# A change to a kernel

A Trainium2 kernel in raw Bass. Each change is traced through the code before it is run; then its result is given, and at the end why.

## The inputs

From the reference program:

~~~python
kernel_name = 'mk_gnn_preln_d4_gnn_r8_d6eeb2'
~~~

The reference program's inputs, by name, type and shape:

~~~text
x: float32 [1250, 512]
src: int32 [21250]
dst: int32 [21250]
edge_attr_128: float32 [21250, 128]
edge_weight: float32 [21250]
edge_weight1: float32 [21250, 1]
L0_gnn_W_self: float32 [512, 512]
L0_gnn_W_neigh: float32 [512, 512]
L0_gnn_bias: float32 [512]
L0_gnn_gamma: float32 [512]
L0_gnn_beta: float32 [512]
L1_gnn_W1: float32 [512, 256]
L1_gnn_b1: float32 [256]
L1_gnn_W2: float32 [256, 512]
L1_gnn_b2: float32 [512]
L2_gnn_W1: float32 [512, 640]
L2_gnn_b1: float32 [512]
L2_gnn_W2: float32 [512, 512]
L2_gnn_b2: float32 [512]
L2_gnn_W_ih: float32 [1536, 512]
L2_gnn_W_hh: float32 [1536, 512]
L2_gnn_b_ih: float32 [1536]
L2_gnn_b_hh: float32 [1536]
L2_gnn_gamma: float32 [512]
L2_gnn_beta: float32 [512]
L2_gnn_run_mean: float32 [512]
L2_gnn_run_var: float32 [512]
L3_gnn_W: float32 [512, 512]
L3_gnn_b: float32 [512]
~~~

## The kernel

This version passes the check below. Parts that the changes do not touch are left out, as marked.

~~~python
from contextlib import ExitStack
from itertools import islice
import concourse.bass as bass
from concourse import mybir
ACT = mybir.ActivationFunctionType
ALU = mybir.AluOpType
AX = mybir.AxisListType
F32 = mybir.dt.float32
F32R = mybir.dt.float32r
BF16 = mybir.dt.bfloat16
I32 = mybir.dt.int32
N = 1250
# ... lines 13 to 16 left out
ROW = 17
TR = 7
TE = TR * ROW
# ... lines 20 to 29 left out
class Engine:
    def __init__(self, sem):
        self.sem, self.n, self.ops, self.seen = sem, 0, [], {}
    def wait(self, *after):
        for t in after:
# ... lines 35 to 40 left out
            if self.seen.get(sem.name, 0) < value:
                self.seen[sem.name] = value
                self.ops.append(lambda e, sem=sem, value=value: e.wait_ge(sem, value))
    def do(self, fn, *after):
        self.wait(*after)
        self.n += 1
        self.ops.append(lambda e: fn(e).then_inc(self.sem, 1))
        return (self.sem, self.n)
    def quiet(self, fn, *after):
        self.wait(*after)
        self.ops.append(fn)
    def last(self):
        return (self.sem, self.n)
    def flag(self, cell, *after):
# ... lines 55 to 58 left out
        self.ops.append(fn)
    def note(self):
        self.n += 1
        self.ops.append(lambda e: e.sem_inc(self.sem, 1))
        return (self.sem, self.n)
    def branch(self, fn):
# ... lines 65 to 67 left out
        self.ops.append(op)
# ... lines 69 to 71 left out
class Slot:
    def __init__(self, sem):
        self.sem, self.n = sem, 0
    def load(self, eng, out, in_, *after):
        eng.wait(*after)
        self.n += 16
        eng.ops.append(lambda e: e.dma_start(out, in_).then_inc(self.sem, 16))
# ... lines 79 to 97 left out
def gnn(nc, io, out):
# ... lines 99 to 108 left out
    pe, act, dve, pool, sp = (Engine(sem(n)) for n in ("s_pe", "s_act", "s_dve", "s_pool", "s_sp"))
# ... lines 110 to 130 left out
    OC = const("oc", [128, 320], BF16)
    RC = const("rc", [128, 320], BF16)
    P_WP = off
    WP = const("wp", [128, 6, 320], BF16)
# ... lines 135 to 169 left out
    P_Y = P_HI + 51200
# ... lines 171 to 184 left out
    TMP = [sb(f"tmp{i}", [128, 3, TE], F32, P_Y + 5760 + 1440 * i) for i in range(6)]
    TPI = [sb(f"tpi{i}", [128, 3, TE], I32, P_Y + 14400 + 1440 * i) for i in range(2)]
    WR = sb("wr", [128, 2, 128], F32, P_Y + 17280)
# ... lines 188 to 195 left out
    TWF = [sb(f"twf{i}", [128, 2, TE], F32, P_W1 + 3520 + 960 * i) for i in range(2)]
# ... lines 197 to 248 left out
    GW_ = [[[sb(f"gw{i}{p}{mat}", [128, 4, 384], F32R, at + 6144 * ((0, 1), (3, 2))[p][mat]) for mat in range(2)] for p in range(2)] for i, at in enumerate((P_W, P_HI + 20480))]
# ... lines 250 to 260 left out
    PS = ctx.enter_context(nc.psum_tensor("PS", [128, 4096], F32))
    def bank(b, n=1):
# ... lines 263 to 267 left out
        pool.do(lambda e, t=t: e.memset(t[:, :, :], 1.0))
    c_nh = pool.do(lambda e: e.memset(NHALF[:, :], -0.5))
    for t in (ONE_B, ONE_F, DR):
        pool.do(lambda e, t=t: e.memset(t[:, :], 1.0))
# ... lines 272 to 302 left out
    act.quiet(lambda e: e.activation(WARM[:, :], NHALF[:1, :1], ACT.Copy), c_nh)
    t_st = [{} for _ in range(5)]
    t_ln = [{} for _ in range(5)]
    def lnstat(l, b, src, *after):
        n = rows(b)
        t = dve.do(lambda e: e.bn_stats(ST[l][:n, b, :], src), *after)
        yield
        t_st[l][b] = dve.do(lambda e: e.bn_aggr(MV[l][:n, b, :], ST[l][:n, b, :]), t, c_ms)
        yield
    def rsqrt(v, y, *after):
        n, k = v.shape
        return pool.do(lambda e: e.tensor_tensor(y, v, NHALF[:n, :k], ALU.pow), c_nh, *after)
    def row_starts():
        t_last = dve.do(lambda e: e.tensor_copy(LASTF[:125, :], LR[:125, :, 2 * ROW - 1]), l_lr)
        yield
        for i in range(NB):
            t = dve.do(lambda e, i=i: e.tensor_scalar(CMP[:125, i, :], TH[:125, :], LASTF[:125, i:i + 1], None, ALU.is_gt), t_last, c_th)
            yield
        t_cmp.append(t)
    def ln0_stats(bs):
        b0, b1 = bs[0], bs[-1] + 1
        for b in bs:
            yield from lnstat(0, b, X[:rows(b), b, :], l_x[b])
        t = dve.do(lambda e: e.tensor_scalar(V0[:, b0:b1], MV[0][:, b0:b1, 1], 1e-5, None, ALU.add), t_st[0][b1 - 1])
        yield
        r = rsqrt(V0[:, b0:b1], RSTD[:, b0:b1], t)
        t = dve.do(lambda e: e.scalar_tensor_tensor(NMR[0][:, b0:b1], MV[0][:, b0:b1, 0], -1.0, RSTD[:, b0:b1], ALU.mult, ALU.mult), r)
        yield
        for b in bs:
            t_ln[0][b] = t
    t_cmp = []
    weave(ln0_stats((0,)), row_starts())
    weave(ln0_stats((1,)))
    t_cmp = t_cmp[0]
    t_h, t_tr, t_hth, t_htl, t_sg, t_sgm, t_s, t_gh, t_gl = ({} for _ in range(9))
    t_wh = [[None] * 4, [None] * 4]
    t_wl = [[None] * 4, [None] * 4]
    def wsplit(m, k):
        t_wh[m][k] = act.do(lambda e: e.activation(WSN[m][0][:, k, :], WRAW[m][:, k, :], ACT.Copy), l_w[m][k])
        t_wl[m][k] = dve.do(lambda e: e.tensor_tensor(WSN[m][1][:, k, :], WRAW[m][:, k, :], WSN[m][0][:, k, :].bitcast(F32), ALU.subtract), t_wh[m][k])
    def norm_relu(l, b, src, scale, *after):
        n = rows(b)
        h = H3[b % 3] if l == 4 else H[b % 2]
        t_h[l, b] = act.do(lambda e: e.activation(h[:n, :], src, ACT.Relu, bias=NMR[l][:n, b:b + 1], scale=scale[:n, :]), *after)
    def trans(l, b, ps, *after):
        n = rows(b)
        h = H3[b % 3] if l == 4 else H[b % 2]
        for k in range(4):
            fn = lambda e, k=k: e.transpose(ps[:, 128 * k:128 * k + n], h[:n, 128 * k:128 * (k + 1)], IDENT[:n, :n])
            if k < 3:
                pe.quiet(fn, t_h[l, b], c_id, *after)
            else:
                t_tr[l, b] = pe.do(fn)
    def ht_hi(l, b, ps, hi, *after):
        n = rows(b)
        src = ps.rearrange("p (k n) -> p k n", k=4)[:, :, :n]
        t_hth[l, b] = act.do(lambda e: e.activation(hi[:, :, :n], src, ACT.Copy), t_tr[l, b], *after)
    def ht_lo(l, b, ps, hi, lo, *after):
        n = rows(b)
        src = ps.rearrange("p (k n) -> p k n", k=4)[:, :, :n]
        t_htl[l, b] = dve.do(lambda e: e.tensor_tensor(lo[:, :, :n], src, hi[:, :, :n].bitcast(F32), ALU.subtract), t_hth[l, b], *after)
    def sg(b, m):
        n = rows(b)
        ps = bank(2 + 2 * m + b % 2)[:n, :]
        mm = [(k, p, w) for k in range(4) for p, w in ((0, 0), (0, 1), (1, 0))]
        for x, (k, p, w) in enumerate(mm):
            fn = lambda e, k=k, p=p, w=w, x=x: e.matmul(ps, HT[b % 2][p][:, k, :n], WSN[m][w][:, k, :], start=(x == 0), stop=(x == 11))
            pe.wait((t_htl if p else t_hth)[0, b], (t_wl if w else t_wh)[m][k])
            if x == 0:
                pe.wait(t_gh.get(b - 2), t_gl.get(b - 2) if m else t_s.get(b - 2))
            if x < 11:
                pe.quiet(fn)
            else:
                t_sg[b] = t_sgm[b, m] = pe.do(fn)
    def g_hi(b):
        n = rows(b)
        t_gh[b] = act.do(lambda e: e.activation(G[0][:n, b, :], bank(4 + b % 2)[:n, :], ACT.Copy), t_sg[b])
    def s_add(b):
        n = rows(b)
        t_s[b] = dve.do(lambda e: e.tensor_tensor(X[:n, b, :], bank(2 + b % 2)[:n, :], BROW[:n, :], ALU.add), t_sgm[b, 0], l_br, t_h[0, b])
        yield
    def g_lo(b):
# ... lines 385 to 393 stand in the diff
    wsplit(0, 2)
    wsplit(0, 3)
    weave(ln0_stats((2, 3)))
    for g in range(3):
        for i in range(NB):
            pe.quiet(lambda e, i=i, g=g: e.matmul(bank(6)[:GW[g], g:g + 1], CMP[:125, i, 125 * g:125 * g + GW[g]], ONE_B[:125, :],
                                                  start=(i == 0), stop=(i == NB - 1)), t_cmp, c_ms)
    for i in range(NB):
        fn = lambda e, i=i: e.matmul(bank(6)[:1, 8:18], ONE_B[:125, :], CMP[:125, i, NW:], start=(i == 0), stop=(i == NB - 1))
        if i < NB - 1:
            pe.quiet(fn)
        else:
            t_cnt = pe.do(fn)
    norm_relu(0, 1, X[:128, 1, :], RSTD[:, 1:2], t_ln[0][1])
    trans(0, 1, bank(1))
    for g0, g1, n in ((0, 2, 125), (2, 3, GN[2])):
        t_idx = dve.do(lambda e, g0=g0, g1=g1, n=n: e.tensor_scalar(IDX[:n, g0:g1], bank(6)[:n, g0:g1], float(N - TR), 2.0 * ROW, ALU.min, ALU.mult), t_cnt)
    t_offs = dve.do(lambda e: e.tensor_scalar(OFFF[:, :], bank(6)[:1, 8:18], float(ROW), float(E - LCAP), ALU.mult, ALU.min), t_cnt)
    t_offs = dve.do(lambda e: e.tensor_copy(OFFS[:, :], OFFF[:, :]), t_offs)
    l_gi = [None] * 3
    l_gf = [None] * 3
    for g in range(3):
        for t, src, lst, name in ((GI, io["ei"], l_gi, "gi"), (GF, io["ef"], l_gf, "gf")):
            s = slot(f"{name}{g}")
            pool.wait(t_idx)
            s.n += 16
            pool.ops.append(lambda e, g=g, t=t, src=src, s=s: e.indirect_dma_start(
                t[:GN[g], g, :, :].rearrange("p j c -> p (j c)"), None, src.rearrange("r a (c o) -> (r a c) o", o=1),
                bass.IndirectOffsetOnAxis(ap=IDX[:GN[g], g:g + 1], axis=0)).then_inc(s.sem, 16))
            lst[g] = (s.sem, s.n)
    sp.wait(t_offs)
    s_mi = slot("mi")
    for b in range(NB):
        h, r = divmod(b, 5)
        s_mi.n += 32
        def fn(e, b=b, h=h, r=r):
            v = e.value_load(OFFS[0:1, b:b + 1], min_val=0, max_val=E - LCAP)
            for a in range(2):
                e.dma_start(MI[LT * r:LT * (r + 1), h, a, :], io["sd"][a:a + 1, bass.ds(v, LCAP)].rearrange("a (j p) -> (a j) p", p=128)).then_inc(s_mi.sem, 16)
        sp.ops.append(fn)
    l_mi = (s_mi.sem, s_mi.n)
    t_codes = {}
    t_ct = {}
    t_cd = []
    t_pre = {}
    def codes(g):
        n = GN[g]
        src = GI[:n, g, :, 0:ROW]
        dst = GI[:n, g, :, ROW:2 * ROW]
        v = lambda t: t[:n, g, :].rearrange("p (j c) -> p j c", c=ROW)
        dl, u, m, q4, rc, oc = TMP
        qi, pi = TPI
        tw = TWF[g % 2]
        w = [act.do(lambda e, a=a: e.activation(tw[:n, a, :].rearrange("p (j c) -> p j c", c=ROW), GF[:n, g, :, ROW * a:ROW * (a + 1)], ACT.Copy),
                    l_gf[g], t_ct.get(g - 2), t_codes.get(g - 2)) for a in range(2)]
        a = dve.do(lambda e: e.tensor_scalar(v(dl), dst, WCOL[:n, g:g + 1], -1.5, ALU.subtract, ALU.add), l_gi[g], c_io)
        yield
        b = dve.do(lambda e: e.tensor_scalar(v(qi), src, 7, 2, ALU.logical_shift_right, ALU.logical_shift_left))
        yield
        c = dve.do(lambda e: e.tensor_scalar(v(pi), src, 127, None, ALU.bitwise_and))
        yield
        f = dve.do(lambda e: e.tensor_tensor(v(u), v(dl), v(dl), ALU.mult), a)
        yield
        b = dve.do(lambda e: e.tensor_copy(v(q4), v(qi)), b)
        yield
        c = dve.do(lambda e: e.tensor_copy(v(oc), v(pi)), c)
        yield
        b = dve.do(lambda e: e.tensor_tensor(v(rc), v(dl), v(q4), ALU.add), b)
        yield
        d = dve.do(lambda e: e.tensor_scalar(v(m), v(u), 4.0, 1024.0, ALU.is_gt, ALU.mult), f)
        yield
        d = dve.do(lambda e: e.scalar_tensor_tensor(v(rc), v(rc), 1.5, v(m), ALU.add, ALU.add), b, d)
        yield
        f = dve.do(lambda e: e.tensor_scalar(u[:n, g, :], u[:n, g, :], 4.0, 0.0, ALU.is_lt, ALU.add, accum_out=CNT[:n, g:g + 1]), d, c_ms)
        yield
        for x in range(4):
            f = dve.do(lambda e, x=x: e.tensor_scalar(m[:n, g, :], dl[:n, g, :], x - 1.5, 0.0, ALU.is_equal, ALU.add, accum_out=CDEG[:n, g, 0, x:x + 1]), f, d)
            yield
            f = dve.do(lambda e, x=x: e.tensor_tensor_reduce(q4[:n, g, :], m[:n, g, :], tw[:n, 0, :], 1.0, 0.0, ALU.mult, ALU.add, accum_out=CDEG[:n, g, 1, x:x + 1]), f, w)
            yield
        t_cd.append(f)
        t_codes[g] = [f]
        t_pre[g] = [c, d, w]
    def codes_trans(g):
        n = GN[g]
        oc, rc, tw, ps = TMP[5], TMP[4], TWF[g % 2], bank(6 + g % 2)
        free = [t_cnt, t_offs, t_idx] if g == 0 else ([] if g == 1 else t_codes[0])
        for k, t in enumerate((oc[:n, g, :], rc[:n, g, :], tw[:n, 0, :], tw[:n, 1, :])):
            fn = lambda e, k=k, t=t: e.transpose(ps[:TE, 128 * k:128 * k + n], t, IDENT[:n, :n])
            if k < 3:
                pe.quiet(fn, t_pre[g], c_id, free)
            else:
                t_ct[g] = pe.do(fn)
    def codes_evac(g):
# ... lines 488 to 501 stand in the diff
        y = dve.do(lambda e: e.tensor_tensor(WP[:TE, 4:6, cols], WR[:TE, :, :n], WP[:TE, 2:4, cols], ALU.subtract), y)
        yield
        t_codes[g].append(y)
    t_c2 = {}
    def codes2():
        t_c2["m"] = dve.do(lambda e: e.tensor_copy(MF[:90, :, :, :], MI[:90, :, :, :]), l_mi)
        yield
    def codes2_trans():
        a = t_c2["m"]
        for a2 in range(2):
            for h in range(2):
                fn = lambda e, a2=a2, h=h: e.transpose(bank(7)[:, 256 * a2 + 90 * h:256 * a2 + 90 * h + 90], MF[:90, h, a2, :], IDENT[:90, :90])
                if (a2, h) == (1, 1):
                    t_c2["t"] = pe.do(fn, a, t_codes[1])
                else:
                    pe.quiet(fn, a, t_codes[1])
    def codes2_evac():
        ps = bank(7)
        x = dve.do(lambda e: e.tensor_copy(SIDX[:, :], ps[:, 0:180]), t_c2["t"])
        yield
        y = dve.do(lambda e: e.tensor_tensor(DLF[:, :], ps[:, 256:436], TBASE[:, :], ALU.subtract), t_c2["t"], c_io)
        yield
        z = dve.do(lambda e: e.tensor_copy(SDL[:, :], DLF[:, :]), y)
        yield
        u = dve.do(lambda e: e.tensor_tensor(DLF[:, :], DLF[:, :], DLF[:, :], ALU.mult), z)
        yield
        u = dve.do(lambda e: e.tensor_scalar(DLF[:, :], DLF[:, :], 62.5 * 62.5, 0.0, ALU.is_lt, ALU.add, accum_out=CNT[:, 3:4]), u)
        yield
        t_c2["c"] = [u, x, y, z]
    def flag():
        c = dve.do(lambda e: e.tensor_reduce(CNT[:, 4:5], CNT[:, 0:3], AX.X, ALU.add), t_codes[2], c_ms)
        p = pe.do(lambda e: e.matmul(bank(7)[:1, 500:502], ONE_F[:, :], CNT[:, 3:5], start=True, stop=True), t_c2["c"], c)
        yield
        f = dve.do(lambda e: e.tensor_scalar(CNT[0:1, 5:7], bank(7)[:1, 500:502], float(E), None, ALU.not_equal), p)
        yield
        f = dve.do(lambda e: e.tensor_tensor(CNT[0:1, 7:8], CNT[0:1, 5:6], CNT[0:1, 6:7], ALU.max), f)
        yield
        t_c2["flag"] = dve.do(lambda e: e.tensor_copy(FLAG[:, :], CNT[0:1, 7:8]), f)
        yield
    degd = nc.dram_tensor("deg_scratch", [2, 128 * NB], F32).ap()
    t_deg = {}
    def degrees():
        for g in range(3):
            l = slot("degd").load(sp, degd[:, 0:4 * NW].rearrange("m (w l) -> w m l", l=4)[125 * g:125 * g + GN[g]], CDEG[:GN[g], g, :, :], t_cd)
        for m in range(2):
            slot("deg").load(sp, DR[NB * m:NB * m + 9, :], degd[m, 0:1152].rearrange("(b p) -> b p", p=128), l, c_ms)
            t_deg["l"] = slot("deg").load(sp, DR[NB * m + 9:NB * m + 10, 0:N - 1152], degd[m:m + 1, 1152:N])
    def degrees_evac():
        t = pe.do(lambda e: e.transpose(bank(0)[:, 0:2 * NB], DR[:, :], IDENT[:2 * NB, :2 * NB]), t_deg["l"], t_hth[0, 8], t_htl[0, 8])
        t_deg["l"] = dve.do(lambda e: e.tensor_copy(DEG[:, :, :], bank(0)[:, 0:2 * NB].rearrange("p (m b) -> p m b", m=2)), t)
        yield
    def dinv1():
        c, w = DEG[:, 0, :], DEG[:, 1, :]
        t = dve.do(lambda e: e.tensor_scalar(RDEG[:, :], c, 1.0, None, ALU.max), t_deg["l"])
        yield
        a = dve.do(lambda e: e.tensor_scalar(w, w, 1.0, None, ALU.add), t_deg["l"])
        yield
        t_deg["r"] = dve.do(lambda e: e.reciprocal(RDEG[:, :], RDEG[:, :]), t)
        yield
        m = dve.do(lambda e: e.tensor_scalar(DMASK[:, :], w, 0.0, None, ALU.is_gt), a)
        yield
        a = dve.do(lambda e: e.tensor_tensor(DTMP[:, :], w, DMASK[:, :], ALU.mult), m)
        yield
        a = dve.do(lambda e: e.tensor_tensor(DTMP[:, :], DTMP[:, :], DMASK[:, :], ALU.subtract), a)
        yield
        a = dve.do(lambda e: e.tensor_scalar(DTMP[:, :], DTMP[:, :], 1.0, None, ALU.add), a)
        yield
        t_deg["p"] = rsqrt(DTMP[:, :], DINV[:, :], a)
    def dinv2():
        t_deg["d"] = dve.do(lambda e: e.tensor_tensor(DINV[:, :], DINV[:, :], DMASK[:, :], ALU.mult), t_deg["p"])
        yield
        yield
    def batch(i, k):
        w0 = 32 * i + 4 * k
        return w0 // 4, w0, min(4, NW - w0)
    NK = [8] * (NB - 1) + [7]
    quarters = [[(i, k) for k in (2 * q, 2 * q + 1) if k < NK[i]] for i in range(NB) for q in range(4)]
    t_oh = {}
    t_build = {}
    def onehots(i, k):
# ... lines 582 to 585 left out
        need = t_codes[min(2, (w0 + nw - 1) // 125)]
        a = dve.do(lambda e: e.tensor_tensor(r[:TE, :, 0, :nw], IO_R[:TE, :, :nw], RC[:TE, sl].unsqueeze(1).to_broadcast([TE, 40, nw]), ALU.is_equal), free, need, c_io)
        yield
        b = dve.do(lambda e: e.tensor_tensor(o[:TE, :, :nw], IO_O[:TE, :, :nw], OC[:TE, sl].unsqueeze(1).to_broadcast([TE, 128, nw]), ALU.is_equal), free)
        yield
        eng = pool if k in (0, 3, 6) else dve
        c = eng.do(lambda e: e.tensor_tensor(r[:TE, :, 1:7, :nw], r[:TE, :, 0:1, :nw].to_broadcast([TE, 40, 6, nw]),
                                             WP[:TE, :, sl].unsqueeze(1).to_broadcast([TE, 40, 6, nw]), ALU.mult), a, free, need)
# ... lines 594 to 604 left out
    def build(i, k):
        x, w0, nw = batch(i, k)
        o, r = OH[x % 4], RR[x % 4]
        ps = pair(x)[:, 512 * (x % 2):512 * (x % 2 + 1)]
        pe.wait(t_oh[x], t_ev.get(pair_before(x)))
        if x == 0:
            pe.wait(t_c2["flag"], t_codes[2])
        if x == 2 * FIRST:
            pe.wait(t_gh[9], t_gl[9], t_gh[8], t_gl[8])
        for j in range(nw):
            c = 128 * j
            for n, (lo, hi, k0, k1) in enumerate(((0, 120, 0, 3), (40, 120, 3, 5), (40, 120, 5, 7))):
                fn = lambda e, j=j, lo=c + lo, hi=c + hi, k0=k0, k1=k1, n=n: e.matmul(
                    ps[:, lo:hi], o[:TE, :, j], r[:TE, :, k0:k1, j].rearrange("p a k -> p k a"), start=(n == 0), stop=(n == 2))
# ... lines 619 to 622 left out
    def evac(i, k):
# ... lines 624 to 628 left out
        for m, (dst, after) in enumerate(((C[i % 2][:, :, :], [t_prw.get(i - 2)]),
# ... lines 630 to 633 left out
            t_ev[x] = act.do(lambda e, d=d, s=s: e.activation(d, s, ACT.Copy), t_build[x], *after)
# ... lines 635 to 652 left out
    def no_codes(e):
        e.memset(RC[:, :], 2000.0).then_inc(q_v, 1)
# ... lines 655 to 690 left out
    def general1_dve(e):
# ... lines 692 to 694 left out
        for m in range(3):
            chain_ops(e, q_v, lambda e: e.memset(SB[:, :], 0.0))
            with e.Fori(0, NB):
                e.memset(SQ[:, :, :], 0.0).then_inc(q_oh, 1)
                with e.Fori(0, SN):
                    got(e, q_ld, 32 if m == 0 else 48)
                    w = SWF[:, 2:3] if m == 0 else SWT[:, 0:1]
                    chain_ops(
# ... lines 703 to 706 left out
                        lambda e: e.tensor_tensor(SWT[:, 1:2], SDI[:, 1, 0:1], SB[:SE, :], ALU.subtract),
# ... lines 708 to 716 left out
                for ps, cols in acc(128 * NB):
                    chain_ops(e, q_v, lambda e: e.tensor_copy(flat[:, cols], ps))
# ... lines 719 to 737 left out
    def general1_pe(e):
        flat = SQ[:, :, :].rearrange("p q d -> p (q d)")
        def spread(start, stop):
            got(e, q_oh, 1)
            for ps, cols in acc(128 * NB):
                t = e.matmul(ps, SO[:, :], flat[:, cols], start=start, stop=stop)
# ... lines 744 to 767 left out
    for k in range(4):
        wsplit(1, k)
# ... lines 770 to 805 left out
    def w1_split():
        l_w1 = slot("w1raw").load(sp, W1RAW[:, :, :], io["L1_W1"].rearrange("(k p) o -> p k o", p=128), t_codes[2], t_c2["c"])
        t_w1.append(act.do(lambda e: e.activation(W1P[0][:, :, :], W1RAW[:, :, :], ACT.Copy), l_w1))
        t_w1.append(pool.do(lambda e: e.tensor_tensor(W1P[1][:, :, :], W1RAW[:, :, :], W1P[0][:, :, :].bitcast(F32), ALU.subtract), t_w1[0]))
# ... lines 810 to 862 left out
        ps = bank(2 + i % 2)
# ... lines 864 to 910 left out
        ps = bank(1)[:n, 0:HID]
# ... lines 912 to 922 left out
    def y_hi(j):
        n = rows(j)
        t_yh[j] = act.do(lambda e: e.activation(Y[0][:n, j, :], bank(1)[:n, 0:HID], ACT.Copy, scale=DINV[:n, j:j + 1]), t_y[j], t_deg["d"])
    def y_lo(j):
        n = rows(j)
        t_yl[j] = dve.do(lambda e: e.scalar_tensor_tensor(Y[1][:n, j, :], bank(1)[:n, 0:HID], DINV[:n, j:j + 1], Y[0][:n, j, :].bitcast(F32), ALU.mult, ALU.subtract), t_yh[j])
# ... lines 929 to 941 left out
    for s, batches in enumerate(quarters):
# ... lines 943 to 956 left out
        if q == 0 and i >= 2:
            other.append(l0_sum(i - 2))
        if q == 1 and i >= 2:
            other.append(rstd(1, i - 2))
        if q == 1 and i >= 1:
            add_beta(i - 1)
        if q == 2 and i >= 2:
            other.append(l0_norm(i - 2))
        if q == 2 and i >= 3:
            other.append(lo2(i - 3))
        if q == 3 and i >= 2:
            other.append(rstd(2, i - 2))
# ... lines 969 to 971 left out
        if q == 0 and i >= 4:
            other.append(y_lo(i - 4))
# ... lines 974 to 983 left out
    def a_hi(d):
        t_ah[d] = act.do(lambda e: e.activation(AHI[:, d, :, :], AW[:, d, :, :], ACT.Copy), t_self[d], t_all[d], t_ms9, t_prw[NB - 2 if d == NB - 2 else NB - 1])
    def a_lo(d, eng):
        t_al[d] = eng.do(lambda e: e.tensor_tensor(ALO[:, d, :, :], AW[:, d, :, :], AHI[:, d, :, :].bitcast(F32), ALU.subtract), t_ah[d])
# ... lines 988 to 992 left out
        ps = bank(2 + d // 2)[:n, HID * (d % 2):HID * (d % 2 + 1)]
# ... lines 994 to 1002 left out
    def conv1(d):
# ... lines 1004 to 1010 left out
        t_xh[d] = act.do(lambda e: e.activation(X1S[0][:n, d, :], XF[i][:n, :], ACT.Copy), t, l_st[8], l_st[9], built)
        t_xl[d] = dve.do(lambda e: e.tensor_tensor(X1S[1][:n, d, :], XF[i][:n, :], X1S[0][:n, d, :].bitcast(F32), ALU.subtract), t_xh[d])
# ... lines 1013 to 1087 left out
    t_pk = dve.do(lambda e: e.tensor_tensor(PK[:, 12:16], PV[:, 28:32], PK[:, 12:16], ALU.subtract), t)
    t_w2p = [act.do(lambda e: e.activation(W2P[0][:, :, :], W2RAW[:, :, :], ACT.Copy), l_w2, t_y[8], t_y[9])]
    t_w2p.append(pool.do(lambda e: e.tensor_tensor(W2P[1][:, :, :], W2RAW[:, :, :], W2P[0][:, :, :].bitcast(F32), ALU.subtract), t_w2p[0]))
# ... lines 1091 to 1117 left out
    def p2_hi(c):
        for f, h, _, ps in p2_parts(c):
            t_agh[c, f] = act.do(lambda e, h=h, ps=ps: e.activation(h, ps, ACT.Copy), t_p2[c, f], t_p1[9])
    def p2_lo(c):
        for f, h, l, ps in p2_parts(c):
            t_agl[c, f] = dve.do(lambda e, h=h, l=l, ps=ps: e.tensor_tensor(l, ps, h.bitcast(F32), ALU.subtract), t_agh[c, f], t_p1[9])
# ... lines 1124 to 1127 left out
        ps = bank(4 + b % 2)[:n, :]
# ... lines 1129 to 1176 left out
        ps = bank(b % 2)
# ... lines 1178 to 1182 left out
    def p_prod(b):
        n = rows(b)
        ps = bank(6 + b % 2)[:n, :]
# ... lines 1186 to 1192 left out
        t_pb[b] = act.do(lambda e: e.activation(PB[b % 2][:n, :], ps, ACT.Copy), t_p[b], l_pd.get(b - 2), p2)
# ... lines 1194 to 1228 left out
    def va_split(k):
        t_va[0].append(act.do(lambda e: e.activation(VA[0][:, k, :], VARAW[:, k, :], ACT.Copy), l_va, p2))
        t_va[1].append(pool.do(lambda e: e.tensor_tensor(VA[1][:, k, :], VARAW[:, k, :], VA[0][:, k, :].bitcast(F32), ALU.subtract), t_va[0][k]))
# ... lines 1232 to 1235 left out
    t_v1 = t_v1 + [act.do(lambda e: e.activation(V1K[:, :], V1S[:, :], ACT.Copy), l_v1, p2)]
    t_v1.append(dve.do(lambda e: e.tensor_tensor(V1K[32:33, :], V1S[32:33, :], V1K[32:33, :].bitcast(F32), ALU.subtract), t_v1[-1]))
    t_vb = [act.do(lambda e: e.activation(VB[0][:, :], VBRAW[:, :], ACT.Copy), l_vb, p2)]
    t_vb.append(pool.do(lambda e: e.tensor_tensor(VB[1][:, :], VBRAW[:, :], VB[0][:, :].bitcast(F32), ALU.subtract), t_vb[0]))
# ... lines 1240 to 1249 left out
    def k_rows():
# ... lines 1251 to 1257 left out
        t_k.append(dve.do(lambda e: e.tensor_tensor(DK[64:65, :N], DKS[64:65, :N], DK[64:65, :N].bitcast(F32), ALU.subtract), a))
        yield
        t_k.append(dve.do(lambda e: e.tensor_tensor(B2K[32:33, :], B2S[32:33, :], B2K[32:33, :].bitcast(F32), ALU.subtract), b))
        yield
    def v2_split(k):
        t_v2[0].append(act.do(lambda e: e.activation(V2[0][:, k, :], V2RAW[:, k, :], ACT.Copy), l_v2, t_k))
        t_v2[1].append(pool.do(lambda e: e.tensor_tensor(V2[1][:, k, :], V2RAW[:, k, :], V2[0][:, k, :].bitcast(F32), ALU.subtract), t_v2[0][k]))
# ... lines 1265 to 1268 left out
    def load_ea(c):
# ... lines 1270 to 1278 left out
        sp.ops.append(fn)
        l_ea[c] = (s.sem, s.n)
    def ea_split(u):
        raw = EAR[u // 3 % 3][:, 2 * (u % 3):2 * (u % 3) + 2, :]
        hi, lo = EA[u % 4]
        t_ea[u] = act.do(lambda e: e.activation(hi[:, :, :], raw, ACT.Copy), l_ea[u // 3], t_z.get(u - 4), p2)
        t_eal[u] = (pool if u % 2 == 0 else dve).do(lambda e: e.tensor_tensor(lo[:, :, :], raw, hi[:, :, :].bitcast(F32), ALU.subtract), t_ea[u])
# ... lines 1286 to 1298 left out
    def gather(u):
        i, before = zslot(u)
# ... lines 1301 to 1305 left out
        for h in range(2):
            s.n += 16
            pool.ops.append(lambda e, h=h: e.indirect_dma_start(
# ... lines 1309 to 1326 left out
    def z_add(u):
        z = ZP[zslot(u)[0]][:, :, :].rearrange("p h n -> p (h n)")
        if added(u):
            t_zp[u] = act.do(lambda e: e.activation(z, zbank(u), ACT.Copy), t_z[u], t_zl.get(zslot(u)[1]), t_tr[3, 8], t_tr[3, 9], t_hadd[8], t_hadd[9], t_vb, t_v1, t_ss[9], [l_pd[8], l_pd[9]] if u < 8 else None)
# ... lines 1331 to 1335 left out
    def z_lo(k):
        u = order[k]
        t_zl[u] = dve.do(lambda e: e.scalar_tensor_tensor(ZSL[k % 2][:, :, :], ZP[zslot(u)[0]][:, :, :], 0.0, ZSH[k % 3][:, :, :].bitcast(F32), ALU.max, ALU.subtract),
# ... lines 1339 to 1343 left out
        ps = bank(4 + b % 2)[:LB, :]
# ... lines 1345 to 1360 left out
    def t_out(b):
        t_ts[b] = act.do(lambda e: e.activation(TS[b % 2][:LB, :], bank(4 + b % 2)[:LB, :], ACT.Copy), t_scb[b], t_tt.get(b - 2), t_p[9])
# ... lines 1363 to 1365 left out
        ps = bank(4 + b % 2)
# ... lines 1367 to 1372 left out
    def tt_hi(b):
        hi = TT[0][:, :, LB * (b % 2):LB * (b % 2 + 1)]
        t_tth[b] = act.do(lambda e: e.activation(hi, tview(b), ACT.Copy), t_tt[b], t_ag.get(b // 2 - 1), t_tpad)
    def tt_lo(b):
        hi, lo = (TT[p][:, :, LB * (b % 2):LB * (b % 2 + 1)] for p in range(2))
        t_ttl[b] = dve.do(lambda e: e.tensor_tensor(lo, tview(b), hi.bitcast(F32), ALU.subtract), t_tth[b], t_ag.get(b // 2 - 1))
        yield
    def agg(j, m):
        ps = bank(6 + m // 2)[:, 256 * (m % 2):256 * (m % 2 + 1)]
# ... lines 1382 to 1391 left out
    def agg_hi(j):
        src = bank(6, 2).rearrange("p (m n) -> p m n", m=4)[:, :, :2 * LB]
        dst = AGT[0][:, :, 2 * LB * j:2 * LB * (j + 1)]
        t_agth[j] = act.do(lambda e: e.activation(dst, src, ACT.Copy), t_ag[j], t_apad)
    def agg_lo(j):
        src = bank(6, 2).rearrange("p (m n) -> p m n", m=4)[:, :, :2 * LB]
        dst, hi = (AGT[p][:, :, 2 * LB * j:2 * LB * (j + 1)] for p in (1, 0))
        t_agtl[j] = dve.do(lambda e: e.tensor_tensor(dst, src, hi.bitcast(F32), ALU.subtract), t_agth[j], t_apad)
# ... lines 1400 to 1411 left out
    def gw_split(m, *pieces):
        t_gwh.setdefault(m, {}), t_gwl.setdefault(m, {})
        for i in pieces or range(8):
# ... lines 1415 to 1425 left out
            t_gwh[m][i] = act.do(lambda e, raw=raw, h=h: e.activation(h, raw, ACT.Copy), l_gw[m] if m else l_gw[0][i], after)
            eng = pool if m or mat else dve
            t_gwl[m][i] = eng.do(lambda e, raw=raw, h=h, l=l: e.tensor_tensor(l, raw, h.bitcast(F32), ALU.subtract), t_gwh[m][i], after)
# ... lines 1429 to 1464 left out
    def gru(m, c):
# ... lines 1466 to 1470 left out
        after = [t_gd[q], t_gt[q]] if q else [t_sc[NU - 1], t_z[NU - 1], t_v2, list(t_gwh[0].values()), list(t_gwl[0].values())]
# ... lines 1472 to 1479 left out
        t = dve.do(lambda e: e.tensor_tensor(DD, HH, T, ALU.subtract), t_gn[m, c], t_hh[m, c], after)
# ... lines 1481 to 1498 left out
        ps = bank(4 * ((3 * m + c) % 2))
# ... lines 1500 to 1550 left out
    def general2_dve(e):
# ... lines 1552 to 1555 left out
        for g in range(2):
            e.memset(UO[:, :, :], 0.0).then_inc(q_oh, 1)
            with e.Fori(0, SN):
                got(e, q_z, 1)
                chain_ops(
# ... lines 1561 to 1563 left out
                    lambda e: e.tensor_scalar(UF[:, 0:1], UI[:, 1:2], float(62 + 5 * LB * g), None, ALU.subtract),
# ... lines 1565 to 1618 left out
    def consume(k):
        nonlocal rows_made, l_x3
        at = lambda x, *fns: later.setdefault(k + x, []).extend(fns)
# ... lines 1622 to 1624 left out
        if 0 <= v < NU and scatter(v):
            b = order[v] // UB
            at(1, lambda: t_out(b), lambda: fix_t(b))
            at(3, lambda: t_trans(b))
            at(4, lambda: tt_hi(b))
            at(5, lambda: weave(tt_lo(b)))
            if b % 2:
                for m in range(4):
                    at(6 + m, lambda m=m: agg(b // 2, m))
                at(10, lambda: agg_hi(b // 2))
                at(11, lambda: weave(agg_lo(b // 2)))
# ... lines 1636 to 1679 left out
    def w3_split():
        l_w3 = slot("w3raw").load(sp, W3RAW[:, :, :], io["L3_WT"].rearrange("(k p) o -> p k o", p=128), list(t_gwh[3].values()), list(t_gwl[3].values()))
        for k in range(4):
            t_w3[0].append(act.do(lambda e, k=k: e.activation(W3[0][:, k, :], W3RAW[:, k, :], ACT.Copy), l_w3, t_gate[2, 2, 3]))
            t_w3[1].append(pool.do(lambda e, k=k: e.tensor_tensor(W3[1][:, k, :], W3RAW[:, k, :], W3[0][:, k, :].bitcast(F32), ALU.subtract), t_w3[0][k], t_gate[2, 2, 3]))
# ... lines 1685 to 1687 left out
    def a1_split(b):
        n = rows(b)
        t_a1h[b] = act.do(lambda e: e.activation(A1[b % 2][0][:, :, :n], A1R[b % 2][:, :, :n], ACT.Copy), l_a1[b], t_o.get(b - 2), t_gate[3, 2, 3])
        t_a1l[b] = pool.do(lambda e: e.tensor_tensor(A1[b % 2][1][:, :, :n], A1R[b % 2][:, :, :n], A1[b % 2][0][:, :, :n].bitcast(F32), ALU.subtract), t_a1h[b], t_o.get(b - 2))
# ... lines 1692 to 1709 left out
        ps = bank(1 + b % 2)
# ... lines 1711 to 1714 left out
    def g3_prod(b):
        n = rows(b)
        ps = bank(3 * (b % 2))[:n, :]
# ... lines 1718 to 1728 left out
        t_g3h[b] = act.do(lambda e: e.activation(G3[0][:n, b, :], ps, ACT.Copy), t_g3[b], t_gate[3, c, 3], t_hh[3, c])
        t_g3l[b] = dve.do(lambda e: e.tensor_tensor(G3[1][:n, b, :], ps, G3[0][:n, b, :].bitcast(F32), ALU.subtract), t_g3h[b])
    def o_prod(b):
        n = rows(b)
        ps = bank(4 + b % 2)[:n, :]
# ... lines 1734 to 1841 left out
~~~

## The check

Each version is built for the chip and then run in the instruction-level simulator with its race detector on. The run must end, and the outputs must be finite and agree with the reference within bounds. A version can fail by a data race, a semaphore race, a deadlock, NaN or inf, wrong values, a read of memory that it has not written, or a refusal by the build. The simulator fills memory that was never written with NaN and refuses most reads of bytes that still belong to an earlier tile.

## Change 1, to the kernel above

~~~diff
--- before.py
+++ after.py
@@ -385,9 +385,9 @@
         n = rows(b)
         t_gl[b] = dve.do(lambda e: e.tensor_tensor(G[1][:n, b, :], bank(4 + b % 2)[:n, :], G[0][:n, b, :].bitcast(F32), ALU.subtract), t_gh[b])
         yield
-    wsplit(0, 0)
     norm_relu(0, 0, X[:128, 0, :], RSTD[:, 0:1], t_ln[0][0])
     trans(0, 0, bank(0))
+    wsplit(0, 0)
     wsplit(0, 1)
     ht_hi(0, 0, bank(0), HT[0][0])
     ht_lo(0, 0, bank(0), HT[0][0], HT[0][1])
@@ -488,14 +488,11 @@
         n = GN[g]
         ps = bank(6 + g % 2)
         cols = slice(125 * g, 125 * g + n)
-        dve.do(lambda e: e.tensor_copy(OC[:TE, cols], ps[:TE, 0:n]), t_ct[g])
-        yield
-        dve.do(lambda e: e.tensor_copy(RC[:TE, cols], ps[:TE, 128:128 + n]))
-        yield
+        for t, at in ((OC, 0), (RC, 128)):
+            t_codes[g].append(act.do(lambda e, t=t, at=at: e.activation(t[:TE, cols], ps[:TE, at:at + n], ACT.Copy), t_ct[g]))
         wps = ps[:TE, 256:512].rearrange("p (a n) -> p a n", a=2)[:, :, :n]
-        y = dve.do(lambda e: e.tensor_copy(WP[:TE, 0:2, cols], wps))
-        yield
-        y = dve.do(lambda e: e.tensor_tensor(WR[:TE, :, :n], wps, WP[:TE, 0:2, cols], ALU.subtract), y)
+        y = act.do(lambda e: e.activation(WP[:TE, 0:2, cols], wps, ACT.Copy))
+        y = dve.do(lambda e: e.tensor_tensor(WR[:TE, :, :n], wps, WP[:TE, 0:2, cols], ALU.subtract), y, t_codes.get(g - 1))
         yield
         y = dve.do(lambda e: e.tensor_copy(WP[:TE, 2:4, cols], WR[:TE, :, :n]), y)
         yield
~~~

### Trace

1. The diff, in order.
 - Hunk 1: `wsplit(0, 0)` moves behind `norm_relu(0, 0, ...)` and `trans(0, 0, bank(0))`. It touches WSN[0][0..1][:, 0], WRAW[0], H[0], bank 0, s_act and s_dve counts.
 - Hunk 2a: the evacuations of OC and RC from bank 6+g%2 move from DVE to ACT; their tokens join `t_codes[g]`.
 - Hunk 2b: the WP[0:2] evacuation moves to ACT, with no explicit wait.
 - Hunk 2c: the WR subtract stays on DVE, waits for y (now an ACT token) and gains `t_codes.get(g - 1)`.

2. Hunk 1. `wsplit` needs `l_w[m][k]` and then `t_wh[m][k]`; neither comes from `norm_relu`. `norm_relu` waits for `t_ln[0][0]`, a DVE token behind pool's RSTD and the X load. Did it rely on anything the ACT half of `wsplit` waited for? It reads X, RSTD, NMR only, all covered by `t_ln`. The first reader of WSN outside `wsplit` is `sg`, which waits `(t_wl if w else t_wh)[m][k]`. Both entries are set by then. Closed.

3. New operands. ACT reads PSUM fp32 and writes SBUF bf16; the Trainium skill's PSUM page allows ScalarE to read any dtype at an aligned address. Offsets 0, 128, 256 give bytes 0, 512, 1024 of a 2048-byte bank. The last pattern is [119, 2, n], partitions from dim 0. Legal.

4. Who orders the ACT reads after the transposes? OC: `t_ct[g]`, the PE token of k=3; the PE count covers k=0..2. RC repeats it. WP has no wait, but it sits behind both on the same queue with no `yield` between, so the queue has already passed that wait. Closed.

5. Does `t_codes[g]` exist at the append? `codes` sets `t_codes[g] = [f]` before `t_pre[g]`, and `codes_trans` needs `t_pre[g]` to make `t_ct[g]`. It exists. Lambdas bind `t` and `at` by default arguments; `cols`, `ps`, `wps` are fixed per generator.

6. Bank collisions: can ACT and DVE touch one bank together? DVE reads `wps` only after y, the last of three ACT reads of this bank. g=0: bank 6, earlier DVE reads t_idx and t_offs are in `free`. g=1: bank 7. g=2: bank 6 again, PE waits `t_codes[0]`, which holds f, OC, RC and the final DVE y; that y follows the WR subtract, which waited for WP's ACT read. `codes2_trans` overwrites bank 7 behind `t_codes[1]` in the same manner. The other printed work of this phase uses banks 0 to 5. Closed.

7. WR is one buffer for all g. Formerly y was a DVE token newer than everything of g-1, so it covered the earlier readers of WR. Now y is an ACT token. For g=1 the subtract waits `t_codes.get(0)`, whose last entry is the final `tensor_tensor` reading WR; g=2 likewise through `t_codes[1]`. For g=0 the get gives None, a form already passed by `t_codes.get(g - 2)`. This presumes that evac(g-1) is exhausted before evac(g); the calling lines are left out. Does g=0 race with older DVE work? y follows `t_ct[0]`, which follows `t_pre[0]` with DVE token d, so DVE work up to d is done, and no older DVE work touches WR.

8. Readers of OC, RC, WP. `onehots` waits `need` before RC's read on DVE; OC's read is later on that queue, so it is covered. Pool's multiply waits `need` itself; final y covers WP[0:2] through the chain. A batch crossing w=125 (w0=124, nw=4) takes `t_codes[1]`, whose ACT and DVE counts are above those of g=0. The memset of RC in `no_codes` comes after `flag`, whose reduce waits `t_codes[2]` with the ACT tokens. The calling place of that branch is left out.

9. Region reuse. `w1_split` loads behind `t_codes[2]`, and PE's `build` waits `t_codes[2]` too. TMP and TWF are read by the PE and DVE as before.

10. Deadlock? Each wait names a token already created in Python order, so every printed queue follows one common order; ACT's wait for `t_ct[g]` adds no cycle.

11. Values. OC holds integers 0..127, exact in bf16; RC's matching codes are small integers. WP is a split whose remainder is taken from the stored high part, so a different rounding of the high part would be absorbed.

12. Weighing. No fault was found. The riskiest access is the WR overwrite by DVE after y moved to ACT, closed by `y, t_codes.get(g - 1)`; next comes RC's ACT write, closed by the tokens in `t_codes[g]`. What remains is hidden calling order. The forecast is that the version passes.

Verdict before the run: it passes the check (chance of passing: 89 in 100).

### Result

The version passed the check.

## Why change 1 passed

A near version failed with a data race:

~~~text
PsumBankConflict: PSUM bank conflict (core 0): DVE READ(PS) and the earlier Activation READ(PS) both use PSUM bank 6, partitions 0-31, and nothing orders them: the earlier instruction is Activation instruction #29 and engine DVE is only synchronized with Activation instructions through #26.
Prior Instruction I-8730 : ACT Activation out=[dt.bfloat16@rc_60_set:[[320, 119], [1, 125]]] in=[dt.float32@PS_set+3200:[[4096, 119], [1, 125]], 0, 1, 0] func=ActivationFunctionType.Copy  update:S[s_act]++1
[cut]
~~~

From that version to this one:

~~~diff
--- before.py
+++ after.py
@@ -492,6 +492,5 @@
             t_codes[g].append(act.do(lambda e, t=t, at=at: e.activation(t[:TE, cols], ps[:TE, at:at + n], ACT.Copy), t_ct[g]))
         wps = ps[:TE, 256:512].rearrange("p (a n) -> p a n", a=2)[:, :, :n]
-        y = dve.do(lambda e: e.tensor_copy(WP[:TE, 0:2, cols], wps), t_ct[g])
-        yield
+        y = act.do(lambda e: e.activation(WP[:TE, 0:2, cols], wps, ACT.Copy))
         y = dve.do(lambda e: e.tensor_tensor(WR[:TE, :, :n], wps, WP[:TE, 0:2, cols], ALU.subtract), y, t_codes.get(g - 1))
         yield
~~~

The weak place is bank 6 or 7 in `codes_evac`, now read by two engines. ACT takes OC, RC and the WP high part; DVE then reads the same bank through `wps` for the WR subtract. The Trainium skill's PSUM page says ScalarE and VectorE must not access one bank × quadrant at once, reads included, even on disjoint columns, and that hardware does not arbitrate.

The order comes from `y = act.do(... WP[:TE, 0:2, cols], wps ...)`. It is issued behind the OC and RC copies on ACT's strict FIFO, and the subtract waits for its count, which covers all three. Its own missing wait is harmless: both earlier ACT copies wait for `t_ct[g]`.

The near version did the WP copy with `dve.do(..., t_ct[g])`. That waits for PE alone. The message names the ACT copy to `rc_60_set` from `PS_set+3200`, which is 3072 + 128, the RC columns of bank 6. It is Activation #29, while DVE was synchronized only through #26. The DVE side is shown only as `READ(PS)`; it is likely that WP copy.

WR's reuse is kept by `t_codes.get(g - 1)`, whose last entry is the subtract that last reads WR.

The trace in hindsight. The forecast was right. Step 6 decided it: DVE reads `wps` "only after y", the last of three ACT reads, which is the edge the near version lacks.

Step 6 is false in "The other printed work of this phase uses banks 0 to 5": `flag` writes and reads `bank(7)[:1, 500:502]`. Its matmul waits for `t_c2["c"]` and for `c`, which follows `t_codes[2]`.

Step 11 holds for what it names, "RC's matching codes", but it leaves the masked entries out: `1024.0, ALU.is_gt, ALU.mult` adds 1024 to them.

Steps 7 and 8 rested on left-out calling lines, for the order of the `codes_evac` calls and the place of `no_codes`. The pass settles those doubts for the checker's run only.

To carry over. When part of a PSUM bank's evacuation moves from DVE to ACT, check that each remaining DVE read of the same bank × quadrant and the ACT reads are ordered one behind the other, not only behind the PE write, since reads on disjoint columns also collide.
